# A change to a kernel

A Trainium2 kernel in raw Bass. Each change is traced through the code before it is run; then its result is given, and at the end why.

## The inputs

The reference program's inputs, by name, type and shape:

~~~text
L0_attn_x: float32 [4, 256, 256]
L0_attn_Wq: float32 [256, 256]
L0_attn_bq: float32 [256]
L0_attn_Wk: float32 [256, 256]
L0_attn_bk: float32 [256]
L0_attn_Wv: float32 [256, 256]
L0_attn_bv: float32 [256]
L0_attn_Wo: float32 [256, 256]
L0_attn_bo: float32 [256]
L0_ffn_router_weight: float32 [64, 256]
L0_ffn_gate_up_proj: float32 [64, 256, 192]
L0_ffn_down_proj: float32 [64, 96, 256]
L0_c: float32 [4, 256]
L0_wmod: float32 [256, 1536]
~~~

## The kernel

This version passes the check below. Parts that the changes do not touch are left out, as marked.

~~~python
import concourse.bass as bass
from concourse import mybir
from contextlib import ExitStack
def adaln_moe_program(nc, x, wqkvT, bias, woT, routerT, gate_up, down, cond, wmod,
                      rope, consts, token_ids, out):
    FP32, BF16, FP16 = mybir.dt.float32, mybir.dt.bfloat16, mybir.dt.float16
    I32, U32 = mybir.dt.int32, mybir.dt.uint32
    ACT, ALU, AX = mybir.ActivationFunctionType, mybir.AluOpType, mybir.AxisListType
    B, S, H = x.shape
    P = 128
    TPB = S // P
    HC = H // P
    NH = 16
    D = H // NH
    E, _, GU = gate_up.shape
    I = GU // 2
    K = 8
    CAP = 128
    TOK = B * S
    SLOTS = E * CAP
    ROW = H + 4
    NACC = 4
    ACCROWS = TOK + CAP
    EW = HC * (GU + 1) + H
    EARLY = 32
    GRP = 8
    SCALE = 1.0 / float(D) ** 0.5
    EPS = 1e-5
    FAR = -3.0e38
    BIGSLOT = 2 * SLOTS
    slot_rows = nc.dram_tensor("slot_rows", [SLOTS, ROW], FP32, kind="Internal").ap()
    sums = [nc.dram_tensor(f"sum{a}", [ACCROWS, H], FP32, kind="Internal").ap() for a in range(NACC)]
    BY_POOL = 1
    LAST = GRP
    mod_dram = nc.dram_tensor("mod_rows", [B, 6 * H], FP32, kind="Internal").ap()
    ctx = ExitStack()
    with ctx:
        def sb(name, shape, dt=FP32):
            return ctx.enter_context(nc.sbuf_tensor(name, shape, dt))
        def sem(name):
            return ctx.enter_context(nc.semaphore(name))
        arena = sb("arena", [P, E * EW])
# ... lines 43 to 51 left out
        NXE = 8
# ... lines 53 to 79 left out
        SC = TPB * S - P
# ... lines 81 to 97 left out
        h2T = scratch([HC, S])
        mod_sb = scratch([6 * H], parts=B)
        before = region(arena, EARLY * EW, EARLY * EW + 2 * 4 * SC)
        wmod_sb = before([HC, 6 * H])
        at = EARLY * EW + 2 * 4 * SC + TPB * NH * 32
        before = region(arena, at, at + NH * S)
        bias_p = before([3, P], BF16, parts=4 * H // P)
        at += NH * S // 2 + HC * S + TPB * H + (TPB + 1) * 2 * H + TPB * NH * 4 * D
        before = region(arena, at, at + 8 * H)
        bias_f = before([2, P], parts=4 * H // P)
        at += 2 * 512
        before = region(arena, at, at + 4 * H)
        mod_t = before([2, 2, H], parts=B)
        early = region(stage, 0, stage.shape[1])
        rope_sb = sb("rope_sb", [P, TPB, 2, D])
# ... lines 113 to 123 left out
        condT = sb("condT", [P, 4, HC, B])
        modT = sb("modT", [P, 4, B])
        stats = sb("stats", [P, B * TPB, 6])
        mv1 = sb("mv1", [P, B * TPB, 2])
# ... lines 128 to 145 left out
        bank = [ctx.enter_context(nc.psum_tensor(f"bank{i}", [P, 512], FP32)) for i in range(8)]
        bank16 = [b[:, :].bitcast(FP16) for b in bank]
        bankb = [b[:, :].bitcast(BF16) for b in bank]
        s_c = sem("consts_loaded")
        s_m = sem("wmod_loaded")
        s_x0 = sem("first_x_loaded")
        s_x = sem("x_loaded")
        s_w2 = sem("wo_and_router_loaded")
        s_w = sem("attn_weights_loaded")
        s_bias = sem("bias_loaded")
        s_b3 = sem("bias3_moved")
        s_md = sem("mod_stored")
        s_mb = sem("mod_broadcast")
        s_ew = sem("early_experts_loaded")
        s_lw = [sem(f"late_experts_loaded{n}") for n in range(3)]
        s_fill = sem("slots_filled")
        s_zero = sem("zero_row_ready")
        vch = sem("vector_chain")
        ach = sem("scalar_chain")
        gch = sem("gpsimd_chain")
        g_csts = sem("consts_converted")
        g_zv = sem("v_zeroed")
        s_ct = sem("cond_loaded")
        s_m0 = sem("wmod_front_loaded")
        a_tanh = sem("tanh_cond")
        v_silu = sem("silu_ready")
        p_mod = sem("mod_in_banks")
        a_mod = sem("mod_rows_copied")
        v_mod = sem("mod_ready")
        p_modT = sem("modT_in_bank")
        v_modT = sem("modT_ready")
        g_bias = sem("bias_split")
        v_var1 = sem("variance1_ready")
        a_rs1 = sem("rstd1_guess")
        v_xn = sem("xn_ready")
        p_xnT = sem("xnT_in_bank")
        a_h1T = sem("h1T_ready")
        p_qkv = sem("qkv_in_banks")
        v_rope = sem("rope_ready")
        a_hi = sem("high_parts_ready")
        v_split = sem("split_ready")
        a_vaug = sem("v_ready")
        p_qkT = sem("qkT_in_banks")
        v_qT = sem("qT_ready")
        a_kT = sem("kT_ready")
        p_s1 = sem("scores_for_max")
        v_max = sem("max_taken")
        v_neg = sem("neg_max_split")
        p_negT = sem("neg_max_T")
        a_negT = sem("neg_max_T_ready")
        p_s2 = sem("scoresT_in_bank")
        a_exp = sem("probs_ready")
        p_pv = sem("pv_done")
        a_att = sem("att_copied")
        p_attq = sem("att_token_major")
        v_att = sem("att_normalised")
        p_attT = sem("attT_in_bank")
        a_attT = sem("attT_ready")
        p_o = sem("o_proj_done")
# ... lines 205 to 242 left out
        def sum_of(e):
            return e % NACC if e < E - LAST else e % 2
        def adds_before(e, a):
            return sum(1 for n in range(e) if sum_of(n) == a)
        ALL = range(TPB)
        chunks = [(g, 0, 4, 0) for g in range(4)] + [(g, i0, 2, 1) for g in range(4) for i0 in (0, 2)]
        def back_bank(what, alt):
            return bank[{"attT": (6, 3), "o": (7, 1), "h2T": (0, 2), "router": (7, 1)}[what][alt]]
        def tiles(ts):
            return slice(ts[0], ts[-1] + 1)
        def rope_part(t, n):
            return (rope1[:, t, n * H:(n + 1) * H].rearrange("p (h o d) -> p h o d", h=NH, o=1)
                    .broadcast_to([P, NH, 2, D]))
        block = ctx.enter_context(nc.Block())
        def linker(eng, chain):
            n = [0]
            def link(ins):
                n[0] += 1
                ins.then_inc(chain, 1)
                eng.wait_ge(chain, n[0])
            def clear():
                eng.sem_clear(chain)
                n[0] = 0
            return link, clear
        @block.sync
        def _(sp):
# ... lines 269 to 271 left out
            sp.dma_start(bias_f[:, 0, :], bias).then_inc(s_bias, 16)
            sp.dma_start(x_sb[:, 0:TPB, :], xr[:, 0:TPB, :]).then_inc(s_x0, 16)
            sp.dma_start(wmod_sb[:, :, 0:2 * H], wm[:, :, 0:2 * H]).then_inc(s_m0, 16)
            sp.dma_start(cst[:, :], consts).then_inc(s_c, 16)
            sp.dma_start(tok[:, :], token_ids).then_inc(s_c, 16)
            sp.dma_start(rope_sb[:, :, :, :], rope.rearrange("(t p) a d -> p t a d", p=P)).then_inc(s_c, 16)
            sp.wait_ge(g_bias, 1)
            for third in range(3):
                sp.dma_start(bias3[third:third + 1, :].rearrange("c (k n) -> c k n", n=P),
                             bias_p[:, third, :]).then_inc(s_b3, 16)
            sp.dma_start(wqkv_sb, wqkvT.rearrange("(k p) n -> p k n", p=P)).then_inc(s_w, 16)
            sp.dma_start(x_sb[:, TPB:, :], xr[:, TPB:, :]).then_inc(s_x, 16)
            sp.dma_start(wmod_sb[:, :, 2 * H:], wm[:, :, 2 * H:]).then_inc(s_m, 16)
            sp.dma_start(wo_sb, woT.rearrange("(k p) n -> p k n", p=P)).then_inc(s_w2, 16)
            sp.dma_start(router_sb[:, :, :], routerT.rearrange("(k p) n -> p k n", p=P)).then_inc(s_w2, 16)
            def load_experts(e0, n, s):
                some = bass.ds(e0, n)
                for k in range(HC):
                    sp.dma_start(expert_w[:, some, k * (GU + 1):k * (GU + 1) + GU],
                                 gate_up[some, k * P:(k + 1) * P, :].rearrange("e p f -> p e f")).then_inc(s, 16)
                sp.dma_start(expert_w[0:I, some, HC * (GU + 1):EW],
                             down[some, :, :].rearrange("e i h -> i e h")).then_inc(s, 16)
            sp.wait_ge(s_zero, 1)
            def fill_slots(n):
                sp.dma_start(slot_rows[n * 1024:(n + 1) * 1024, :].rearrange("(e c) r -> c e r", c=CAP),
                             zero_row[:, None, :].broadcast_to([P, 8, ROW])).then_inc(s_fill, 16)
            for n in range(2):
                fill_slots(n)
            sp.wait_ge(v_mod, 1)
            sp.dma_start(mod_dram[:, 2 * H:], mod_sb[:, 2 * H:]).then_inc(s_md, 16)
            sp.wait_ge(s_md, 16)
            sp.dma_start(modB, mod_dram[None, :, 2 * H:5 * H].broadcast_to([P, B, 3 * H])).then_inc(s_mb, 16)
            sp.dma_start(gbB[:, :, :], mod_dram[None, :, 5 * H:6 * H].broadcast_to([P, B, H])).then_inc(s_mb, 16)
            for n in range(2, 8):
                fill_slots(n)
            for a in range(NACC):
                sp.dma_start(sums[a].rearrange("(n p) h -> p n h", p=P),
                             zero_row[:, None, 0:H].broadcast_to([P, ACCROWS // P, H])).then_inc(s_fill, 16)
            for e0 in range(0, EARLY, GRP):
                load_experts(e0, GRP, s_ew)
            sp.wait_ge(v_slot, B * TPB)
            load_experts(EARLY, GRP, s_lw[0])
            sp.wait_ge(g_scat, 16 * K * B * TPB)
            def load_slots(i, j, first):
                e = GRP * i + j
                if not first:
                    sp.wait_ge(v_meta, e - GRP + 1)
                    sp.wait_ge(p_xeT, e - GRP + 1)
                sp.dma_start(xe[:, j, :], slot_rows.rearrange("(e c) r -> c e r", c=CAP)[:, e, :]).then_inc(xe_ld[j], 16)
            for j in range(GRP):
                load_slots(0, j, True)
            def load_eight(i, s, first_expert, every):
                for j in range(GRP):
                    load_slots(i, j, False)
                    if s is not None and j % every == 0:
                        load_experts(first_expert + 2 * j // every, 2, s)
            load_eight(1, s_lw[1], EARLY + GRP, 2)
# ... lines 329 to 346 left out
            sp.wait_ge(s_out, 16 * B)
        @block.gpsimd
        def _(pool):
            link, clear = linker(pool, gch)
            nc.gpsimd.memset(ones3, 1.0)
            pool.wait_ge(s_bias, 16)
            link(nc.gpsimd.tensor_copy(bias_p[:, 0, :], bias_f[:, 0, :]))
            link(nc.gpsimd.tensor_tensor(bias_f[:, 1, :], bias_f[:, 0, :], bias_p[:, 0, :], ALU.subtract))
            link(nc.gpsimd.tensor_copy(bias_p[:, 1, :], bias_f[:, 1, :]))
            link(nc.gpsimd.tensor_tensor(bias_f[:, 0, :], bias_f[:, 1, :], bias_p[:, 1, :], ALU.subtract))
            nc.gpsimd.tensor_copy(bias_p[:, 2, :], bias_f[:, 0, :]).then_inc(g_bias, 1)
            link(nc.gpsimd.memset(zero_row[:, :], 0.0))
            pool.wait_ge(s_c, 48)
            nc.gpsimd.tensor_copy(zero_row[:, H + 2:H + 3].bitcast(I32), tok[:, B * TPB:B * TPB + 1]).then_inc(s_zero, 1)
            def fresh_rows(b):
                nc.gpsimd.memset(rows[:, :, H + 3:H + 4], 0.0)
                nc.gpsimd.tensor_copy(rows[:, :, H + 2:H + 3].bitcast(I32),
                                      tok[:, TPB * b:TPB * (b + 1)].rearrange("p (t o) -> p t o", o=1)).then_inc(g_free, 1)
            fresh_rows(0)
            nc.gpsimd.tensor_copy(ident16, ident)
            nc.gpsimd.memset(v_aug, 0.0).then_inc(g_zv, 1)
            pool.wait_ge(g_zv, 1)
            nc.gpsimd.memset(v_aug[:, :, :, D:D + 1], 1.0)
            nc.gpsimd.tensor_copy(identb, ident)
            nc.gpsimd.tensor_copy(maskb, cst[:, P:2 * P]).then_inc(g_csts, 1)
            nc.gpsimd.tensor_copy(maskTb, cst[:, 2 * P:3 * P])
            nc.gpsimd.tensor_copy(prefixb, cst[:, 3 * P:4 * P])
            nc.gpsimd.tensor_copy(pickb[:, :, :], cst[:, 4 * P:4 * P + NH, None].broadcast_to([P, NH, P])).then_inc(g_csts, 1)
            pool.wait_ge(s_w2, 32)
            def router_columns(e0, e1):
                for k in range(HC):
                    c = k * (GU + 1) + GU
                    nc.gpsimd.tensor_copy(expert_w[:, e0:e1, c:c + 1],
                                          router_sb[:, k, e0:e1].rearrange("p (e o) -> p e o", o=1)).then_inc(g_rcol, 1)
            router_columns(0, EARLY)
            pool.wait_ge(s_fill, 16 * (8 + NACC))
            def scatter(b):
                src, idx = rows, slot_idx
                pool.wait_ge(g_free, b + 1)
                if b < B - 1:
                    pool.wait_ge(v_slot, TPB * (b + 1))
                    nc.gpsimd.tensor_copy(sent_idx[:, :, :], slot_idx[:, :, :])
                    nc.gpsimd.tensor_copy(sent[:, :, :], rows[:, :, :]).then_inc(g_sent, 1)
                    pool.wait_ge(g_sent, b + 1)
                    fresh_rows(b + 1)
                    src, idx = sent, sent_idx
                for t in range(TPB):
                    pool.wait_ge(v_slot, TPB * b + t + 1)
                    for k in range(K):
                        pool.indirect_dma_start(
                            slot_rows, bass.IndirectOffsetOnAxis(ap=idx[:, t, k:k + 1], axis=0),
                            src[:, t, :], None, bounds_check=SLOTS - 1, oob_is_err=False).then_inc(g_scat, 16)
            for b in range(B):
                scatter(b)
                pool.wait_ge(g_scat, 16 * K * (b + 1) * TPB)
            router_columns(EARLY, E)
            def add_expert(e):
                a, j = sum_of(e), e % GRP
                pool.wait_ge(v_ye, e + 1)
                if adds_before(e, a):
                    pool.wait_ge(added[a], 16 * adds_before(e, a))
                pool.indirect_dma_start(
                    sums[a], bass.IndirectOffsetOnAxis(ap=meta[:, j, 2:3].bitcast(U32), axis=0),
                    ye[:, j % NACC, :], None, bounds_check=ACCROWS - 1, oob_is_err=True,
                    compute_op=ALU.add).then_inc(added[a], 16)
            for e in range(E):
                add_expert(e)
            ts = slice(TPB * BY_POOL, TPB * BY_POOL + TPB)
            s0, s1 = part[:, 0, BY_POOL, 0, :, :], part[:, 0, BY_POOL, 1, :, :]
            gb = gbB[:, BY_POOL:BY_POOL + 1, :].broadcast_to([P, TPB, H])
            pool.wait_ge(v_pair, 1)
            pool.wait_ge(sum_ld[0][BY_POOL], 32)
            clear()
            link(nc.gpsimd.tensor_tensor(s0, s0, s1, ALU.add))
            link(nc.gpsimd.tensor_tensor(s0, s0, gb, ALU.mult))
            nc.gpsimd.tensor_tensor(x_sb[:, ts, :], x_sb[:, ts, :], s0, ALU.add).then_inc(g_out, 1)
        @block.scalar
        def _(act):
            link, clear = linker(act, ach)
            act.wait_ge(s_ct, 16)
            nc.scalar.activation(condT[:, 1, :, :], condT[:, 0, :, :], ACT.Tanh, scale=0.5).then_inc(a_tanh, 1)
            nc.scalar.preload_act_table_set("natural_log_exp_and_others")
            def rstd_guess(rs):
                link(nc.scalar.activation(rs[:, 1, :], rs[:, 0, :], ACT.Ln))
                return nc.scalar.activation(rs[:, 2, :], rs[:, 1, :], ACT.Exp, scale=-0.5)
            act.wait_ge(v_var1, 1)
            rstd_guess(rs1[:, :, 0:TPB]).then_inc(a_rs1, 1)
            act.wait_ge(v_modT, 1)
            def front(it):
                act.wait_ge(p_xnT, it + 1)
                for k in range(HC):
                    nc.scalar.activation(h1T[:, k, :], bank[3][:, k * S:(k + 1) * S], ACT.Identity,
                                         bias=modT[:, k, bass.ts(it, 1)], scale=modT[:, 2 + k, bass.ts(it, 1)]).then_inc(a_h1T, 1)
            def high(it, t):
                act.wait_ge(v_rope, TPB * it + t + 1)
                nc.scalar.activation(q_split[:, t, :, 0:2, :], rope_part(t, 0), ACT.Copy).then_inc(a_hi, 1)
                nc.scalar.activation(k_split[:, t, :, 0::2, :], rope_part(t, 1), ACT.Copy).then_inc(a_hi, 1)
            def softmax(b, it):
                n = 0
                for g in range(4):
                    if g >= 2:
                        act.wait_ge(p_pv, 4 * b + g - 1)
                    for part in range(3):
                        act.wait_ge(p_s2, 12 * b + n + 1)
                        dst = probT[:, g % 2, part * 512:(part + 1) * 512]
                        nc.scalar.activation(dst, bank[4 + n % 3][:, :], ACT.Exp, scale=SCALE).then_inc(a_exp, 1)
                        n += 1
                    if it is not None and g in (1, 2):
                        high(it, g - 1)
                    if g >= 2:
                        half = g - 2
                        act.wait_ge(p_pv, 4 * b + 2 * half + 2)
                        nc.scalar.activation(att_sb[:, half, :], bank[7][:, :], ACT.Copy).then_inc(a_att, 1)
            def v_copy(it):
                act.wait_ge(p_qkv, TPB * (it + 1))
                nc.scalar.activation(v_aug[:, :, :, 0:D], bank[3][:, :].rearrange("p (t h d) -> p t h d", t=TPB, h=NH),
                                     ACT.Copy).then_inc(a_vaug, 1)
            def k_copy(it, t):
                act.wait_ge(p_qkT, 4 * it + 2 * t + 2)
                src = bank16[(0, 3)[t]].rearrange("p (g q) -> p g q", q=P)
                nc.scalar.activation(kT[:, :, t * P:(t + 1) * P], src, ACT.Copy).then_inc(a_kT, 1)
            def att_copy(ts, n, alt):
                act.wait_ge(p_attT, n)
                q = slice(ts[0] * P, (ts[-1] + 1) * P)
                nc.scalar.activation(attT[:, :, q], back_bank("attT", alt)[:, :].rearrange("p (k q) -> p k q", k=HC)[:, :, q],
                                     ACT.Copy).then_inc(a_attT, 1)
            def rstd(ts, n):
                act.wait_ge(v_x2, n)
                rstd_guess(rs2[:, :, tiles(ts)]).then_inc(a_rs2, 1)
            def h2_copy(ts, n, alt):
                act.wait_ge(p_h2T, n)
                q = slice(ts[0] * P, (ts[-1] + 1) * P)
                nc.scalar.activation(h2T[:, :, q], back_bank("h2T", alt)[:, :].rearrange("p (k q) -> p k q", k=HC)[:, :, q],
                                     ACT.Copy).then_inc(a_h2T, 1)
            def exp_sums(ts, n):
                act.wait_ge(v_top, n)
                for t in ts:
                    nc.scalar.activation(exp8[:, t, :], top8[:, t, :], ACT.Exp, bias=rows[:, t, H:H + 1],
                                         accum_out=sum8[:, t:t + 1]).then_inc(a_sum, 1)
            def negs(it):
                act.wait_ge(p_negT, it + 1)
                nc.scalar.activation(negT, bankb[0][:, 0:S], ACT.Copy).then_inc(a_negT, 1)
            front(0)
            act.wait_ge(v_var1, 2)
            rstd_guess(rs1[:, :, TPB:2 * TPB]).then_inc(a_rs1, 1)
            high(0, 0)
            high(0, 1)
            act.wait_ge(p_mod, 1)
            for n in range(1, 3):
                nc.scalar.activation(mod_sb[:, n * 512:(n + 1) * 512], bank[5 + n][0:B, :], ACT.Copy).then_inc(a_mod, 1)
            act.wait_ge(g_csts, 1)
            v_copy(0)
            k_copy(0, 0)
            k_copy(0, 1)
            front(1)
            act.wait_ge(v_var1, 3)
            rstd_guess(rs1[:, :, 2 * TPB:]).then_inc(a_rs1, 1)
            negs(0)
            def one_round(it, more):
                softmax(it - 1, it)
                v_copy(it)
                k_copy(it, 0)
                att_copy(ALL, it, 0)
                k_copy(it, 1)
                if more:
                    front(it + 1)
                rstd(ALL, it)
                h2_copy(ALL, it, 0)
                exp_sums(ALL, it)
                negs(it)
            with act.Fori(1, B - 1) as it:
                clear()
                one_round(it, True)
            clear()
            one_round(B - 1, False)
            softmax(B - 1, None)
            for t in ALL:
                att_copy((t,), B + t, t)
            rstd((0,), B)
            h2_copy((0,), B, 0)
            rstd((1,), B + 1)
            exp_sums((0,), B)
            h2_copy((1,), B + 1, 1)
            exp_sums((1,), B + 1)
            nc.scalar.preload_act_table_set("exp_and_others")
            def expert_steps(i, j, first, last):
# ... lines 533 to 563 left out
        def _(pe):
            mm = nc.tensor.matmul
            def keep_warm(n, idle=bank[0]):
                for _ in range(n):
                    mm(idle[:, :], onesb, onesb[:, None, :].broadcast_to([P, 4, P]), start=True, stop=True)
# ... lines 569 to 579 left out
            def mod_rows():
                pe.wait_ge(s_m, 16)
                for n in range(1, 3):
                    for k in range(HC):
                        last = mm(bank[5 + n][0:B, :], condT[:, 3, k, :], wmod_sb[:, k, n * 512:(n + 1) * 512],
                                  start=k == 0, stop=k == HC - 1)
                last.then_inc(p_mod, 1)
            def front(it):
                if not isinstance(it, int) or it > 0:
                    pe.wait_ge(a_kT, TPB * it)
                pe.wait_ge(v_xn, it + 1)
                for t in range(TPB):
                    for k in range(HC):
                        last = nc.tensor.transpose(bank[3][:, k * S + t * P:k * S + (t + 1) * P],
                                                   xn[:, t, k * P:(k + 1) * P], ident)
                last.then_inc(p_xnT, 1)
            def qkv(it, t, what=(0, 1)):
                pe.wait_ge(a_h1T, HC * (it + 1))
                for n in what:
                    dst, c0, c1 = ((bank[1 + t][:, :], 0, 2 * H), (bank[3][:, t * H:(t + 1) * H], 2 * H, 3 * H))[n]
                    for k in range(HC):
                        mm(dst, h1T[:, k, t * P:(t + 1) * P], wqkv_sb[:, k, c0:c1], start=k == 0, stop=False)
                    last = mm(dst, ones3, bias3[:, c0:c1], start=False, stop=True)
                if 1 in what:
                    last.then_inc(p_qkv, 1)
            def split_transposes(it, t):
                pe.wait_ge(v_split, TPB * it + t + 1)
                if t == 1:
                    pe.wait_ge(a_vaug, it + 1)
                for src, bk in ((q_split, (1, 2)[t]), (k_split, (0, 3)[t])):
                    flat = src[:, t, :, :, :].rearrange("p h a c -> p (h a c)")
                    for g in range(NH // 2):
                        last = nc.tensor.transpose(bank16[bk][:, g * P:(g + 1) * P], flat[:, g * P:(g + 1) * P], ident16)
                    last.then_inc(p_qkT, 1)
            def scores_for_max(it, n0, n1, b):
                for n in range(n0, n1):
                    g, i0, nh, qt = chunks[n]
                    if n in (0, 4):
                        pe.wait_ge(v_qT, TPB * it + qt + 1)
                        pe.wait_ge(a_kT, TPB * it + qt + 1)
                    r = slice(row0[g], row0[g] + 64)
                    heads = groups[g][i0:i0 + nh]
                    bk = bank[4 + n % 3]
                    if n >= 3:
                        pe.wait_ge(v_max, 12 * it + n - 2)
                    elif b is None and n == 2:
                        pe.wait_ge(v_mod, 1)
                    w = (qt + 1) * P
                    view = bk[:, 0:len(heads) * w].rearrange("p (h k) -> p h k", k=w)
                    mm(view[:, :, w - P:w], identb, maskb[:, None, :].broadcast_to([P, len(heads), P]),
                       start=True, stop=False, skip_group_check=True)
                    for i, h in enumerate(heads):
                        last = mm(view[:, i, :], qT[r, h // 2, qt * P:(qt + 1) * P], kT[r, h // 2, 0:w],
                                  start=False, stop=i == len(heads) - 1, skip_group_check=True)
                    last.then_inc(p_s1, 1)
            def neg_transposes(it):
                pe.wait_ge(v_neg, it + 1)
                for t in range(TPB):
                    last = nc.tensor.transpose(bankb[0][:, t * P:(t + 1) * P],
                                               neg2[:, t, :, :, :].rearrange("p a c h -> p (a c h)"), identb)
                last.then_inc(p_negT, 1)
            def attend(b):
                pe.wait_ge(a_negT, b + 1)
                n = 0
                def pv(g):
                    if g == 0:
                        pe.wait_ge(v_rank, b + 1)
                    pe.wait_ge(a_exp, 12 * b + 3 * g + 3)
                    if g == 2:
                        pe.wait_ge(a_att, 2 * b + 1)
                    for kt in range(TPB):
                        for i, h in enumerate(groups[g]):
                            c = (g % 2) * S
                            src = (probT[:, g % 2, i * S:(i + 1) * S] if kt == 0 else
                                   probT[:, g % 2, 4 * S + i * P:4 * S + (i + 1) * P])
# ... lines 655 to 678 left out
            def att_transposes(b):
                pe.wait_ge(a_att, 2 * b + 2)
                for t in range(TPB):
                    for g in range(4):
                        last = nc.tensor.transpose(bank[4 + t][:, g * P:(g + 1) * P],
                                                   att_sb[:, g // 2, (g % 2) * S + t * P:(g % 2) * S + (t + 1) * P], ident)
                    last.then_inc(p_attq, 1)
            def out_transposes(b, ts, alt):
                for t in ts:
                    pe.wait_ge(v_att, TPB * b + t + 1)
                    for k in range(HC):
                        last = nc.tensor.transpose(back_bank("attT", alt)[:, k * S + t * P:k * S + (t + 1) * P],
                                                   att_tok[:, t, k * P:(k + 1) * P], ident)
                last.then_inc(p_attT, 1)
            def o_proj(ts, n, alt):
                pe.wait_ge(a_attT, n)
                for t in ts:
                    dst = back_bank("o", alt)[:, t * H:(t + 1) * H]
                    for k in range(HC):
                        mm(dst, attT[:, k, t * P:(t + 1) * P], wo_sb[:, k, :], start=k == 0, stop=False)
                    last = mm(dst, ones3, bias3[:, 3 * H:4 * H], start=False, stop=True)
                last.then_inc(p_o, 1)
            def h2_transposes(ts, n, alt):
                pe.wait_ge(v_h2, n)
                for t in ts:
                    for k in range(HC):
                        last = nc.tensor.transpose(back_bank("h2T", alt)[:, k * S + t * P:k * S + (t + 1) * P],
                                                   rows[:, t, k * P:(k + 1) * P], ident)
                last.then_inc(p_h2T, 1)
            def router(ts, n, alt):
                pe.wait_ge(a_h2T, n)
                for t in ts:
                    for k in range(HC):
                        last = mm(back_bank("router", alt)[:, t * E:(t + 1) * E], h2T[:, k, t * P:(t + 1) * P],
                                  router_sb[:, k, :], start=k == 0, stop=k == HC - 1)
                last.then_inc(p_log, 1)
            def ranks(ts, n, alt):
                pe.wait_ge(v_sel, n)
                for t in ts:
                    dst = back_bank("router", alt)[:, 256 + t * E:256 + (t + 1) * E]
                    mm(dst, prefixb, sel[:, t, :], start=True, stop=False)
                    last = mm(dst, onesb, seen[:, t, :], start=False, stop=True)
                last.then_inc(p_cum, 1)
            def one_round(it, more):
                b = it - 1
                attend(b)
                split_transposes(it, 0)
                att_transposes(b)
                split_transposes(it, 1)
                out_transposes(b, ALL, 0)
                scores_for_max(it, 0, 2, b)
                o_proj(ALL, it, 0)
                scores_for_max(it, 2, 5, b)
                if more:
                    front(it + 1)
                    keep_warm(4)
                    qkv(it + 1, 0)
                else:
                    keep_warm(12)
                scores_for_max(it, 5, 7, b)
                keep_warm(2)
                h2_transposes(ALL, it, 0)
                scores_for_max(it, 7, 8, b)
                router(ALL, it, 0)
                scores_for_max(it, 8, 11, b)
                if more:
                    qkv(it + 1, 1, (0,))
                else:
                    keep_warm(6)
                ranks(ALL, it, 0)
                scores_for_max(it, 11, 12, b)
                if more:
                    qkv(it + 1, 1, (1,))
                keep_warm(4 if more else 8)
                neg_transposes(it)
                keep_warm(3, bank[4])
            front(0)
            keep_warm(10)
            pe.wait_ge(s_w, 16)
            pe.wait_ge(s_b3, 48)
            qkv(0, 0)
            qkv(0, 1)
            mod_rows()
            keep_warm(4)
            pe.wait_ge(s_w2, 32)
            pe.wait_ge(g_csts, 1)
            split_transposes(0, 0)
            split_transposes(0, 1)
            scores_for_max(0, 0, 3, None)
            front(1)
            scores_for_max(0, 3, 6, None)
            qkv(1, 0)
            scores_for_max(0, 6, 12, None)
            qkv(1, 1)
            pe.wait_ge(g_csts, 2)
            neg_transposes(0)
            with pe.Fori(1, B - 1) as it:
                one_round(it, True)
            one_round(B - 1, False)
            attend(B - 1)
            att_transposes(B - 1)
            for t in ALL:
                out_transposes(B - 1, (t,), t)
                o_proj((t,), B + t, t)
            for t in ALL:
                keep_warm(4)
                h2_transposes((t,), B + t, t)
                router((t,), B + t, t)
                ranks((t,), B + t, t)
            pe.wait_ge(v_slot, TPB * B)
            pe.wait_ge(g_scat, 16 * K * B * TPB)
            keep_warm(7)
            pe.wait_ge(g_rcol, HC)
            pe.wait_ge(s_ew, 16 * 3 * EARLY // GRP)
            def expert_steps(i, j, first, last_):
                s = GRP * i + j
                if not last_:
                    pe.wait_ge(xe_ld[j], 16 * i + 16)
                    if not (first and j < 2):
                        pe.wait_ge(a_xeT, s - 1)
                    for k in range(HC):
# ... lines 800 to 837 left out
            with pe.Fori(EARLY // GRP + half, E // GRP) as i:
                for j in range(GRP):
                    expert_steps(i, j, False, False)
            for j in range(3):
                expert_steps(E // GRP, j, False, True)
        @block.vector
        def _(dve):
            link, clear = linker(dve, vch)
            V = nc.vector
            V.memset(onesb, 1.0).then_inc(v_ones, 1)
            dve.wait_ge(a_tanh, 1)
            link(V.scalar_tensor_tensor(condT[:, 2, :, :], condT[:, 1, :, :], 1.0, condT[:, 0, :, :], ALU.add, ALU.mult))
            V.tensor_scalar(condT[:, 3, :, :], condT[:, 2, :, :], 0.5, None, ALU.mult).then_inc(v_silu, 1)
            def statistics(n0, n1):
                for n in range(n0, n1):
                    link(V.bn_stats(stats[:, n, :], x_sb[:, n, :]))
                for n in range(n0, n1):
                    link(V.bn_aggr(mv1[:, n, :], stats[:, n, :]))
                V.tensor_scalar(rs1[:, 0, n0:n1], mv1[:, n0:n1, 1], EPS, None, ALU.add).then_inc(v_var1, 1)
            def refine(rs):
                link(V.scalar_tensor_tensor(rs[:, 1, :], rs[:, 2, :], -0.5, rs[:, 2, :], ALU.mult, ALU.mult))
                link(V.tensor_tensor(rs[:, 1, :], rs[:, 1, :], rs[:, 0, :], ALU.mult))
                link(V.scalar_tensor_tensor(rs[:, 3, :], rs[:, 1, :], 1.5, rs[:, 2, :], ALU.add, ALU.mult))
            dve.wait_ge(s_x0, 16)
            statistics(0, TPB)
            dve.wait_ge(p_modT, 1)
            modv = bank[4][:, 0:4 * B].rearrange("p (n b) -> p n b", b=B)
            link(V.tensor_copy(modT[:, 0:2, :], modv[:, 0:2, :]))
            V.tensor_scalar(modT[:, 2:4, :], modv[:, 2:4, :], 1.0, None, ALU.add).then_inc(v_modT, 1)
            dve.wait_ge(a_rs1, 1)
            refine(rs1[:, :, 0:TPB])
            def modulation_rows():
                dve.wait_ge(a_mod, 2)
                link(V.tensor_scalar(mod_sb[:, 4 * H:5 * H], mod_sb[:, 4 * H:5 * H], 1.0, None, ALU.add))
                g = mod_sb[:, 2 * H:].rearrange("p (n h) -> p n h", h=H)[:, 0::3, :]
                link(V.tensor_scalar(mod_t[:, 0, :, :], g, 0.0, 2.0, ALU.is_ge, ALU.mult))
                link(V.tensor_scalar(mod_t[:, 0, :, :], mod_t[:, 0, :, :], 1.0, None, ALU.subtract))
                link(V.scalar_tensor_tensor(mod_t[:, 1, :, :], g, -1.0, g, ALU.mult, ALU.max))
                V.scalar_tensor_tensor(g, mod_t[:, 1, :, :], 0.25, mod_t[:, 0, :, :], ALU.max, ALU.mult).then_inc(v_mod, 1)
            def normalise(it):
                for t in range(TPB):
                    n = TPB * it + t
                    ins = V.tensor_scalar(xn[:, t, :], x_sb[:, n, :], mv1[:, n, 0:1], rs1[:, 3, bass.ts(n, 1)],
                                          ALU.subtract, ALU.mult)
                    if t == TPB - 1:
                        ins.then_inc(v_xn, 1)
                    else:
                        link(ins)
            def rope_tile(it, t):
                dve.wait_ge(p_qkv, TPB * it + t + 1)
                qk = bank[1 + t][:, :]
                pairs = qk.rearrange("p (m i two) -> p m i two", i=D // 2, two=2)
                r2 = rope2.rearrange("p (m i two) -> p m i two", i=D // 2, two=2)
                heads = 2 * NH
                cos = rope_sb[:, t, 0, None, :].broadcast_to([P, heads, D])
                sin = rope_sb[:, t, 1, :].rearrange("p (i two) -> p i two", two=2)
                link(V.tensor_tensor(rope1[:, t, :].rearrange("p (m d) -> p m d", d=D),
                                     qk.rearrange("p (m d) -> p m d", d=D), cos, ALU.mult))
                for o in range(2):
                    link(V.tensor_tensor(r2[:, :, :, o], pairs[:, :, :, 1 - o],
                                         sin[:, None, :, o].broadcast_to([P, heads, D // 2]), ALU.mult))
                V.tensor_tensor(rope1[:, t, :], rope1[:, t, :], rope2, ALU.add).then_inc(v_rope, 1)
                dve.wait_ge(v_rope, TPB * it + t + 1)
            def low(it, t):
                dve.wait_ge(a_hi, 2 * (TPB * it + t + 1))
                link(V.tensor_tensor(q_split[:, t, :, 2:4, :], rope_part(t, 0), q_split[:, t, :, 0:2, :], ALU.subtract))
                V.tensor_tensor(k_split[:, t, :, 1::2, :], rope_part(t, 1), k_split[:, t, :, 0::2, :],
                                ALU.subtract).then_inc(v_split, 1)
            def q_copy(it, t):
                dve.wait_ge(p_qkT, 4 * it + 2 * t + 1)
                src = bank16[(1, 2)[t]].rearrange("p (g q) -> p g q", q=P)
                V.tensor_copy(qT[:, :, t * P:(t + 1) * P], src).then_inc(v_qT, 1)
            def maxima(it, n0, n1):
                for n in range(n0, n1):
                    g, i0, nh, qt = chunks[n]
                    par, half = g // 2, g % 2
                    dve.wait_ge(p_s1, 12 * it + n + 1)
                    w = (qt + 1) * P
                    src = bank[4 + n % 3][:, 0:nh * w].rearrange("p (h k) -> p h k", k=w)
                    h0 = par + 8 * half + 2 * i0
                    V.tensor_reduce(rmax[:, qt, h0:h0 + 2 * nh - 1:2], src, AX.X, ALU.max).then_inc(v_max, 1)
            def split_maxima(it):
                dve.wait_ge(v_max, 12 * (it + 1))
                neg = negr[:, :, None, :].broadcast_to([P, TPB, 2, NH])
                link(V.tensor_scalar(negr[:, :, :], rmax[:, :, :], -1.0, None, ALU.mult))
                link(V.tensor_copy(neg2[:, :, :, 0, :], neg))
                V.tensor_tensor(neg2[:, :, :, 1, :], neg, neg2[:, :, :, 0, :], ALU.subtract).then_inc(v_neg, 1)
            def attention_out(b):
                for t in range(TPB):
                    dve.wait_ge(p_attq, TPB * b + t + 1)
                    src = bank[4 + t][:, :].rearrange("p (m c) -> p m c", c=32)
                    link(V.reciprocal(rden[:, t, :], src[:, :, D]))
                    dst = att_tok[:, t, :].rearrange("p (m par d) -> p par m d", par=2, d=D)
                    V.tensor_tensor(dst, src[:, :, 0:D].rearrange("p (par m) d -> p par m d", par=2),
                                    rden[:, t, :].rearrange("p (par m o) -> p par m o", par=2, o=1).broadcast_to([P, 2, NH // 2, D]),
                                    ALU.mult).then_inc(v_att, 1)
            def residual(b, ts, n, alt):
                dve.wait_ge(p_o, n)
# ... lines 936 to 938 left out
                link(V.tensor_tensor(r2[:, for_all, :], back_bank("o", alt)[:, :].rearrange("p (t h) -> p t h", t=TPB)[:, for_all, :],
                                     mrow(b, 0, ts), ALU.mult))
                link(V.tensor_tensor(xb, xb, r2[:, for_all, :], ALU.add))
                for t in ts:
                    link(V.bn_stats(stats[:, t, :], x_sb[:, TPB * b + t, :]))
                for t in ts:
                    link(V.bn_aggr(mv2[:, t, :], stats[:, t, :]))
                V.tensor_scalar(rs2[:, 0, for_all], mv2[:, for_all, 1], EPS, None, ALU.add).then_inc(v_x2, 1)
            def hidden_rows(b, ts, n):
                a = tiles(ts)
                dve.wait_ge(g_free, b + 1)
                dve.wait_ge(a_rs2, n)
                refine(rs2[:, :, a])
                for t in ts:
                    link(V.tensor_scalar(r2[:, t, :], x_sb[:, TPB * b + t, :], mv2[:, t, 0:1], rs2[:, 3, t:t + 1],
                                         ALU.subtract, ALU.mult))
                link(V.tensor_tensor(r2[:, a, :], r2[:, a, :], mrow(b, 2, ts), ALU.mult))
                V.tensor_tensor(rows[:, a, 0:H], r2[:, a, :], mrow(b, 1, ts), ALU.add).then_inc(v_h2, 1)
            def picks(ts, n, alt):
                a = tiles(ts)
                dve.wait_ge(p_log, n)
                link(V.tensor_copy(logit[:, a, :], back_bank("router", alt)[:, 0:TPB * E].rearrange("p (t e) -> p t e", t=TPB)[:, a, :]))
                for t in ts:
                    link(V.max(top8[:, t, :], logit[:, t, :]))
                V.tensor_scalar(rows[:, a, H:H + 1], top8[:, a, 0:1], -1.0, None, ALU.mult).then_inc(v_top, 1)
                for t in ts:
                    link(V.match_replace(logit_rep[:, t, :], top8[:, t, :], logit[:, t, :], FAR))
                last = V.tensor_tensor(sel[:, a, :], logit[:, a, :], logit_rep[:, a, :], ALU.not_equal)
                for t in ts:
                    if t + 1 < TPB:
                        link(last)
                        last = V.tensor_tensor(seen[:, t + 1, :], seen[:, t, :], sel[:, t, :], ALU.add)
                last.then_inc(v_sel, 1)
                dve.wait_ge(v_sel, n)
            def slots(b, ts, n, alt):
                a = tiles(ts)
                dve.wait_ge(p_cum, n)
                rank = back_bank("router", alt)[:, 256:256 + TPB * E].rearrange("p (t e) -> p t e", t=TPB)[:, a, :]
                link(V.scalar_tensor_tensor(code[:, 0, a, :], rank, float(CAP), sel[:, a, :], ALU.is_le, ALU.mult))
                base = cst[:, None, 4 * P + NH:4 * P + NH + E].broadcast_to([P, len(ts), E])
                V.scalar_tensor_tensor(code[:, 1, a, :], rank, -1.0, base, ALU.mult, ALU.add).then_inc(v_rank, 1)
                dve.wait_ge(v_rank, n + 1)
                link(V.tensor_tensor(code[:, 0, a, :], code[:, 0, a, :], code[:, 1, a, :], ALU.mult))
                if len(ts) == TPB:
                    link(V.tensor_tensor(seen[:, 0, :], seen[:, TPB - 1, :], sel[:, TPB - 1, :], ALU.add))
                for t in ts:
                    link(V.max(code8[:, t, :], code[:, 0, t, :]))
                dve.wait_ge(a_sum, TPB * b + ts[-1] + 1)
                link(V.reciprocal(rows[:, a, H + 1], sum8[:, a]))
                for t in ts:
                    V.tensor_scalar(slot_idx[:, t, :], code8[:, t, :], -1.0, float(BIGSLOT), ALU.mult, ALU.add).then_inc(v_slot, 1)
            def n_chain():
                return chain_count[0]
            chain_count = [0]
            plain_link, plain_clear = link, clear
            def link(ins):
                chain_count[0] += 1
                plain_link(ins)
            def clear():
                chain_count[0] = 0
                plain_clear()
            r2 = rope2.rearrange("p (t h) -> p t h", t=TPB)
            def mrow(b, n, ts):
                return modB[:, bass.ts(b, 1), n * H:(n + 1) * H].broadcast_to([P, len(ts), H])
            normalise(0)
            V.memset(seen[:, :, :], 0.0).then_inc(v_rank, 1)
            dve.wait_ge(v_rank, 1)
            link(V.memset(neg2[:, :, :, :, :], 0.0))
            dve.wait_ge(s_c, 48)
            dve.wait_ge(s_x, 16)
            statistics(TPB, 2 * TPB)
            dve.wait_ge(a_rs1, 2)
            refine(rs1[:, :, TPB:2 * TPB])
            rope_tile(0, 0)
            rope_tile(0, 1)
            low(0, 0)
            low(0, 1)
            normalise(1)
            q_copy(0, 0)
            q_copy(0, 1)
            maxima(0, 0, 2)
            modulation_rows()
            maxima(0, 2, 6)
            statistics(2 * TPB, B * TPB)
            maxima(0, 6, 12)
            dve.wait_ge(a_rs1, 3)
            refine(rs1[:, :, 2 * TPB:])
            split_maxima(0)
            def one_round(it, more):
                b = it - 1
                rope_tile(it, 0)
                rope_tile(it, 1)
                low(it, 0)
                low(it, 1)
                if more:
                    normalise(it + 1)
                q_copy(it, 0)
                attention_out(b)
                q_copy(it, 1)
                maxima(it, 0, 2)
                residual(b, ALL, it, 0)
                maxima(it, 2, 4)
                hidden_rows(b, ALL, it)
                maxima(it, 4, 8)
                picks(ALL, it, 0)
                maxima(it, 8, 12)
                split_maxima(it)
                slots(b, ALL, it, 0)
            with dve.Fori(1, B - 1) as it:
                clear()
                one_round(it, True)
            clear()
            one_round(B - 1, False)
            clear()
            attention_out(B - 1)
            residual(B - 1, (0,), B, 0)
# ... lines 1055 to 1061 left out
            def expert_steps(i, j, first, last_):
# ... lines 1063 to 1068 left out
                if not (first and j < 1) and not (last_ and j > 0):
# ... lines 1070 to 1072 left out
                    if not (first and j < 3):
                        dve.wait_ge(p_hidT, s - 2)
                    link(V.scalar_tensor_tensor(hid0[:, q % 2, :], tanhg[:, q % 2, :], 1.0, gu[:, 0:I], ALU.add, ALU.mult))
                    V.scalar_tensor_tensor(hid[:, q % 2, :], hid0[:, q % 2, :], 0.5, gu[:, I:GU],
                                           ALU.mult, ALU.mult).then_inc(v_hid, 1)
                if not (first and j < 3):
                    q = (j - 3) % GRP
# ... lines 1080 to 1087 left out
                    V.tensor_scalar(ye[:, q % NACC, :], bank[6 + q % 2][:, 0:H], gatew[:, q:q + 1], meta[:, q, 1:2],
                                    ALU.mult, ALU.mult).then_inc(v_ye, 1)
            clear()
            for j in range(GRP):
                expert_steps(0, j, True, False)
            with dve.Fori(1, E // GRP - 1) as i:
                clear()
                for j in range(GRP):
                    expert_steps(i, j, False, False)
            clear()
            def gated(b, pair):
                dve.wait_ge(sum_ld[pair][b], 32)
                ts = slice(TPB * b, TPB * b + TPB)
                s0, s1 = part[:, pair, b, 0, :, :], part[:, pair, b, 1, :, :]
                link(V.tensor_tensor(s0, s0, s1, ALU.add))
                link(V.tensor_tensor(s0, s0, gbB[:, b:b + 1, :].broadcast_to([P, TPB, H]), ALU.mult))
                return V.tensor_tensor(x_sb[:, ts, :], x_sb[:, ts, :], s0, ALU.add)
            for j in range(GRP):
                expert_steps(E // GRP - 1, j, False, False)
# ... lines 1107 to 1115 left out
def kernel(**inputs):
# ... lines 1117 to 1121 left out
    B, S, H = a["attn_x"].shape
    D, P, E, CAP = 16, 128, a["ffn_router_weight"].shape[0], 128
# ... lines 1124 to 1155 left out
    args = [nc.dram_tensor(f"in_{n}", v.shape, mybir.dt.from_np(v.dtype), kind="ExternalInput").ap()
            for n, v in arrays.items()]
    args.append(nc.dram_tensor("out_y", (B, S, H), mybir.dt.float32, kind="ExternalOutput").ap())
# ... lines 1159 to 1162 left out
~~~

## The check

Each version is built for the chip and then run in the instruction-level simulator with its race detector on. The run must end, and the outputs must be finite and agree with the reference within bounds. A version can fail by a data race, a semaphore race, a deadlock, NaN or inf, wrong values, a read of memory that it has not written, or a refusal by the build. The simulator fills memory that was never written with NaN and refuses most reads of bytes that still belong to an earlier tile. The race detector takes semaphore waits and drains, with what follows from them, as order. Queue order serves between TensorE's matmuls and transposes, except in the row-tile case below; on another engine it does not order a compute instruction's write after an earlier compute instruction's read, whatever the distance. It also counts as data races, when nothing orders them, two engines on one PSUM bank and 32-partition quadrant, reads included; two matmuls from different row tiles of one tiling mode into one bank and quadrant; and two Pool instructions in which different Q7 cores both read or both write the same 16 partitions, the cores being counted from each operand's start partition. A wait on an engine's compute instruction covers its earlier compute instructions. Most reads of SBUF or PSUM bytes last written under another tensor's name are refused, padding included.

## Change 1, to the kernel above

~~~diff
--- before.py
+++ after.py
@@ -171,9 +171,9 @@
         v_silu = sem("silu_ready")
         p_mod = sem("mod_in_banks")
         a_mod = sem("mod_rows_copied")
-        v_mod = sem("mod_ready")
+        g_mod = sem("mod_ready")
         p_modT = sem("modT_in_bank")
-        v_modT = sem("modT_ready")
+        g_modT = sem("modT_ready")
         g_bias = sem("bias_split")
         v_var1 = sem("variance1_ready")
         a_rs1 = sem("rstd1_guess")
@@ -297,7 +297,7 @@
                              zero_row[:, None, :].broadcast_to([P, 8, ROW])).then_inc(s_fill, 16)
             for n in range(2):
                 fill_slots(n)
-            sp.wait_ge(v_mod, 1)
+            sp.wait_ge(g_mod, 1)
             sp.dma_start(mod_dram[:, 2 * H:], mod_sb[:, 2 * H:]).then_inc(s_md, 16)
             sp.wait_ge(s_md, 16)
             sp.dma_start(modB, mod_dram[None, :, 2 * H:5 * H].broadcast_to([P, B, 3 * H])).then_inc(s_mb, 16)
@@ -379,6 +379,16 @@
                     nc.gpsimd.tensor_copy(expert_w[:, e0:e1, c:c + 1],
                                           router_sb[:, k, e0:e1].rearrange("p (e o) -> p e o", o=1)).then_inc(g_rcol, 1)
             router_columns(0, EARLY)
+            pool.wait_ge(a_mod, 2)
+            clear()
+            nc.gpsimd.tensor_scalar(mod_sb[:, 4 * H:5 * H], mod_sb[:, 4 * H:5 * H], 1.0, None, ALU.add)
+            g = mod_sb[:, 2 * H:].rearrange("p (n h) -> p n h", h=H)[:, 0::3, :]
+            sign, size = mod_t[:, 0, :, :], mod_t[:, 1, :, :]
+            link(nc.gpsimd.tensor_scalar(sign, g, 0.0, 2.0, ALU.is_ge, ALU.mult))
+            link(nc.gpsimd.tensor_scalar(sign, sign, 1.0, None, ALU.subtract))
+            link(nc.gpsimd.tensor_tensor(size, g, sign, ALU.mult))
+            link(nc.gpsimd.tensor_scalar(size, size, 0.25, None, ALU.max))
+            nc.gpsimd.tensor_tensor(g, size, sign, ALU.mult).then_inc(g_mod, 1)
             pool.wait_ge(s_fill, 16 * (8 + NACC))
             def scatter(b):
                 src, idx = rows, slot_idx
@@ -431,7 +441,7 @@
                 return nc.scalar.activation(rs[:, 2, :], rs[:, 1, :], ACT.Exp, scale=-0.5)
             act.wait_ge(v_var1, 1)
             rstd_guess(rs1[:, :, 0:TPB]).then_inc(a_rs1, 1)
-            act.wait_ge(v_modT, 1)
+            act.wait_ge(g_modT, 1)
             def front(it):
                 act.wait_ge(p_xnT, it + 1)
                 for k in range(HC):
@@ -499,9 +509,9 @@
             k_copy(0, 0)
             k_copy(0, 1)
             front(1)
+            negs(0)
             act.wait_ge(v_var1, 3)
             rstd_guess(rs1[:, :, 2 * TPB:]).then_inc(a_rs1, 1)
-            negs(0)
             def one_round(it, more):
                 softmax(it - 1, it)
                 v_copy(it)
@@ -623,7 +633,7 @@
                     if n >= 3:
                         pe.wait_ge(v_max, 12 * it + n - 2)
                     elif b is None and n == 2:
-                        pe.wait_ge(v_mod, 1)
+                        pe.wait_ge(a_mod, 2)
                     w = (qt + 1) * P
                     view = bk[:, 0:len(heads) * w].rearrange("p (h k) -> p h k", k=w)
                     mm(view[:, :, w - P:w], identb, maskb[:, None, :].broadcast_to([P, len(heads), P]),
@@ -768,7 +778,8 @@
             front(1)
             scores_for_max(0, 3, 6, None)
             qkv(1, 0)
-            scores_for_max(0, 6, 12, None)
+            scores_for_max(0, 6, 9, None)
+            scores_for_max(0, 9, 12, None)
             qkv(1, 1)
             pe.wait_ge(g_csts, 2)
             neg_transposes(0)
@@ -863,17 +874,9 @@
             dve.wait_ge(p_modT, 1)
             modv = bank[4][:, 0:4 * B].rearrange("p (n b) -> p n b", b=B)
             link(V.tensor_copy(modT[:, 0:2, :], modv[:, 0:2, :]))
-            V.tensor_scalar(modT[:, 2:4, :], modv[:, 2:4, :], 1.0, None, ALU.add).then_inc(v_modT, 1)
+            V.tensor_scalar(modT[:, 2:4, :], modv[:, 2:4, :], 1.0, None, ALU.add).then_inc(g_modT, 1)
             dve.wait_ge(a_rs1, 1)
             refine(rs1[:, :, 0:TPB])
-            def modulation_rows():
-                dve.wait_ge(a_mod, 2)
-                link(V.tensor_scalar(mod_sb[:, 4 * H:5 * H], mod_sb[:, 4 * H:5 * H], 1.0, None, ALU.add))
-                g = mod_sb[:, 2 * H:].rearrange("p (n h) -> p n h", h=H)[:, 0::3, :]
-                link(V.tensor_scalar(mod_t[:, 0, :, :], g, 0.0, 2.0, ALU.is_ge, ALU.mult))
-                link(V.tensor_scalar(mod_t[:, 0, :, :], mod_t[:, 0, :, :], 1.0, None, ALU.subtract))
-                link(V.scalar_tensor_tensor(mod_t[:, 1, :, :], g, -1.0, g, ALU.mult, ALU.max))
-                V.scalar_tensor_tensor(g, mod_t[:, 1, :, :], 0.25, mod_t[:, 0, :, :], ALU.max, ALU.mult).then_inc(v_mod, 1)
             def normalise(it):
                 for t in range(TPB):
                     n = TPB * it + t
@@ -1016,14 +1019,13 @@
             normalise(1)
             q_copy(0, 0)
             q_copy(0, 1)
-            maxima(0, 0, 2)
-            modulation_rows()
-            maxima(0, 2, 6)
+            maxima(0, 0, 4)
+            maxima(0, 4, 6)
+            maxima(0, 6, 12)
+            split_maxima(0)
             statistics(2 * TPB, B * TPB)
-            maxima(0, 6, 12)
             dve.wait_ge(a_rs1, 3)
             refine(rs1[:, :, 2 * TPB:])
-            split_maxima(0)
             def one_round(it, more):
                 b = it - 1
                 rope_tile(it, 0)
~~~

### Trace

1. The diff in its order.
- `v_mod` and `v_modT` become `g_mod` and `g_modT`. SP's `v_mod` wait becomes `g_mod`.
- Pool, after `router_columns(0, EARLY)`: a wait on `a_mod`, a clear of `gch`, and six instructions on `mod_sb` and `mod_t`, the last incrementing `g_mod`.
- ACT: the wait on `modT` is renamed, and `negs(0)` moves ahead of the third `rstd_guess`.
- PE: `scores_for_max` at n = 2 waits `a_mod` 2 instead of `v_mod` 1. The range 6..12 is split at 9.
- DVE: the increment on `modT` is renamed, `modulation_rows` is removed, the maxima are regrouped, and `split_maxima(0)` moves ahead of the last `statistics`.

2. The renames. `g_modT` is incremented once by `V.tensor_scalar(modT[:, 2:4, :], ...).then_inc(g_modT, 1)` and ACT waits for 1. Only the name differs, and the producer is still DVE. No printed line still uses `v_mod` or `v_modT`. SP's `sp.wait_ge(g_mod, 1)` is met by the last Pool instruction alone.

3. Does the Pool block read written bytes? The line `P = 128` is printed, and `probT` with `part * 512` for three parts gives 4·SC = 1536, so SC = 384, S = 256, TPB = 2. The packing of `wmod_sb` ([HC, 6H] in 2·4·SC = 3072 words) gives H = 256, HC = 2, D = 16. ACT writes `mod_sb[:, n * 512:(n + 1) * 512]` for n = 1, 2, which is words 512..1535, that is 2H..6H. `pool.wait_ge(a_mod, 2)` covers both. Every word the block reads from `mod_sb` has been written.

4. Hazards inside the block. The first `tensor_scalar` on 4H:5H has no link. `g` takes sections 0 and 3 of `mod_sb[:, 2H:]`, namely 2H:3H and 5H:6H, so it is disjoint from 4H:5H. The following four instructions are linked, each waiting for its own increment. The last one reads `size` and `sign` and rewrites `g`, after every reader of `g` has been waited for. SP's wait on `g_mod` covers the unlinked first instruction, because a wait on an engine's compute instruction covers its earlier compute instructions. Nothing is open here.

5. Values. `sign` = 2·(g ≥ 0) − 1 is ±1. `size` = g·sign = |g|, then max with 0.25, and the product restores the sign. The removed form took max(−g, g), then max with 0.25, times the same sign. The results agree. All operands are fp32 SBUF views, with no PSUM operand, so the rule that GpSimd cannot touch PSUM, from the Trainium skill's page "PSUM — Partial Sum Buffer", is kept.

6. The clear of `gch`. Before it there are five links: four on the bias and one on `zero_row`. Each waits for its count before the next instruction issues. The clear follows count 5 fully reached. Four more links follow, all waited for, before the final `clear()`. No increment is left loose.

7. The PE wait at n = 2. `bk = bank[4 + 2 % 3]` is bank 6. Rows of the modulation sit in banks 6 and 7 and are read by two ACT copies, each incrementing `a_mod`. At 2 both reads are finished, so the PE write to bank 6 is ordered. The old wait went through DVE for no further PSUM reason.

8. Can anything block? PE's `neg_transposes(0)` follows `qkv(1, 1)`, which needs `a_h1T` = 4 from ACT's `front(1)`, placed before `negs(0)`. `split_maxima(0)` needs `v_max` 12, produced just ahead of it. ACT's `negs(0)` therefore completes, then waits for `v_var1` 3, which DVE raises in `statistics(2 * TPB, B * TPB)` without needing ACT. DVE next waits for `a_rs1` 3. SP waits for `g_mod` after two fills, and Pool reaches its block needing only `s_w2`, `s_c`, `s_bias` and `a_mod`, all issued or produced earlier. The wait `s_fill` follows the block. No cycle appears.

9. The moved `statistics` writes `stats`, `mv1` and `rs1[:, 0, 4:]`. `normalise(2)` in round 1 reads them after `refine`, linked on DVE. That holds.

10. Whose bytes are those of `mod_t`? It is an overlay: `before = region(arena, at, at + 4 * H)`. The scratch declarations are left out, but the increments of `at` name their sizes in words:
- 3072 for `probT`, TPB·NH·32 = 1024 for `v_aug`;
- NH·S//2 = 2048 for `qT` and `kT` in fp16;
- HC·S = 512 for `h1T`, TPB·H = 512 for `xn`, 3·2H = 1536 for `rope1` and `rope2`;
- TPB·NH·4·D = 2048 for `q_split` and `k_split`.

At that point `bias_f` is laid over 8H = 2048 words, then `at += 2 * 512`, which is the size of `att_sb` ([2, 512]). The next 4H = 1024 words carry `mod_t` ([2, 2, H] = 1024). The round buffers not yet placed before `h2T` are `att_tok` (TPB·H = 512) and `attT` (HC·S = 512), which fill exactly that range. So `mod_t` most plausibly shares partitions 0..B−1 of `att_tok` and `attT`.

11. Is Pool's use of `mod_t` ordered before round 1 overwrites it? Formerly DVE used `mod_t` before `maxima(0, 2, 6)`, and its later increments carried that order. Now the only signal after Pool's accesses is `g_mod`, and only SP waits on it. SP's path leads through `s_md` to `s_mb`.
 - DVE in round 1, it = 1, b = 0: `rope_tile`, `low`, `normalise(2)`, `q_copy`, then `attention_out(0)`. It waits `p_attq` ≥ 1 and writes `att_tok[:, 0, :]`.
 - `p_attq` comes from PE's `att_transposes(0)`, which waits `a_att` 2. ACT's copies wait `p_pv`. PE's printed waits in `attend(0)` are `a_negT` 1, `v_rank` 1, `a_exp` and `a_att`.
 - `a_negT` leads to `p_negT`, `v_neg`, `v_max`, and scores n = 2 now stop at `a_mod` 2, which comes before Pool's block starts.

12. Could another Pool signal close it? `g_csts` and `g_free` 1 precede the block. `g_sent` and `g_scat` follow it, but their waiters come after round 1's `attention_out`. `g_rcol` is waited for only by the expert stage. The load of `modB` can gate `residual(0)` (its first lines are left out), yet DVE issues `residual` after `attention_out(0)`. ACT's `att_copy(ALL, 1, 0)` writes `attT` upon `p_attT` and also precedes `residual`. Part of `attend` is left out, but none of its printed waits reaches Pool.

13. Does Pool's usual earliness help? No. Being early in time is not an order, and the block also sits behind `s_w2` and sixteen-bit-free column copies: `router_columns(0, EARLY)` only adds HC = 2 instructions. The detector counts semaphore order, so the write of `att_tok` or `attT` stays unordered with Pool's accesses of `mod_t`.

14. Weighing. Arithmetic, port legality, PSUM reuse, clears and progress hold. The fault met is the cross-engine reuse of the `mod_t` bytes in round 1: Pool reads and writes them, DVE or ACT writes them, and nothing lies between. The values would probably still agree. The remaining doubt is the layout behind the left-out scratch lines, though the offsets add up exactly. The forecast is a data race in SBUF.

Verdict before the run: it fails with a data race (chance of passing: 13 in 100).

### Result

The version failed with a data race.

~~~text
RaceCondition: Single-core race (core 0)
WRITE(arena) without proper synchronization with prior op READ(arena) which is Pool instruction #31, but this WRITE is only synchronized with Pool instructions through #23.
Prior Instruction I-476 :  PL TensorTensor wait:S[gpsimd_chain]>=4 out=[dt.float32@arena_set+39488:[[41088, 4], [768, 2], [1, 256]]] in=[dt.float32@arena_set+32832:[[41088, 4], [1, 512]], dt.float32@arena_set+32320:[[41088, 4], [1, 512]]] op=AluOpType.mult  update:S[mod_ready]++1
Current Instruction I-3830 : DVE TensorTensor wait:S[vector_chain]>=10 out=[dt.float32@arena_set+32320:[[41088, 128], [16, 2], [32, 8], [1, 16]]] in=[dt.float32@bank4_set:[[512, 128], [32, 16], [1, 16]], dt.float32@rden_set:[[32, 128], [1, 16], [0, 16]]] op=AluOpType.mult  update:S[att_normalised]++1
~~~

## Trying a fix

Step 11 found it: I-476 reads `sign` at 32320, where I-3830 (`attention_out`, `att_normalised`) writes `att_tok`; DVE knows Pool only through #23, not #31. DVE needs `g_mod` before round 1; ACT's `attT` write likely follows through `v_att` and `p_attT`.

~~~diff
--- before.py
+++ after.py
@@ -1027,4 +1027,5 @@
             dve.wait_ge(a_rs1, 3)
             refine(rs1[:, :, 2 * TPB:])
+            dve.wait_ge(g_mod, 1)
             def one_round(it, more):
                 b = it - 1
~~~

The last Pool instruction of the block raises `g_mod`, so DVE's wait covers every access to `mod_t` before any `att_tok` write, in the loop and after it. Pool's block needs `a_mod`, `s_w2` and earlier loads, none of which waits for DVE's new stop, so no cycle appears. The count stays at 1 and no bytes are added. A second fault behind left-out lines remains possible, but the printed orders around `mod_sb` and the banks hold. Chance of passing: 90 in 100.

The patched version passed the check.

The run bears out that one DVE wait orders the later accesses to the bytes of `att_tok` after Pool's block; the patched version was not run on a chip. It cures the fault and keeps the work on Pool. It gives up the overlap of that block with DVE's round 1 work ahead of `attention_out(0)`, since the wait stands before `rope_tile(1, 0)`. That `attT` shares bytes with `mod_t` remains a guess at left-out scratch lines. No other printed place needs mending.

## Why change 1 failed

The deciding rule comes from the check: accesses of two engines to the same bytes, at least one of them a write, need an order that semaphore waits or drains make. The Trainium skill's page "Trainium Architecture — The Big Picture" likewise says that engines synchronise only through semaphores. Before the change `modulation_rows` ran on DVE itself, and DVE's later waits covered its last reader of `mod_t`. A chip has no such order either, so a late Pool could read or overwrite attention data. Whether the timing lets that happen was not run.

The trace in hindsight. Steps 10 to 12 decided it, and the message and the pass of the patched version bear out their conclusion about `att_tok`.

Step 8 is false in "needing only `s_w2`, `s_c`, `s_bias` and `a_mod`": Pool also waits on `g_zv` and on its own chain, both met by Pool itself, so there is still no cycle.

Step 9 is false in "reads them": `normalise(2)` reads `mv1` and `rs1[:, 3]`, not `stats` or `rs1[:, 0, 4:]`. `bn_aggr` reads `stats`; ACT's `rstd_guess` and DVE's `refine` read the other. The order still holds.

Step 11 is false in "the only signal after Pool's accesses is `g_mod`": `g_sent`, `g_free` 2 and `g_scat` follow too, as step 12 partly says. Pool raises them only after a wait on `v_slot`, which DVE first increments in `slots` of round 1, after `attention_out(0)`.

Step 12 is false in "none of its printed waits reaches Pool": `a_negT` leads back to `pe.wait_ge(g_csts, 2)`, but that increment precedes the block, so the conclusion stands.

Step 10 is false in "`bias_f` is laid over 8H = 2048 words": the region spans 8H words, but `bias_f` is declared `[2, P]`, which is 256. The address of `mod_t` comes from the increments of `at`, so it does not change.

Step 10 rested on left-out scratch lines; the message's address settles the `att_tok` part, while the `attT` overlap stays unshown. Step 12 also rested on the partly left-out `attend`, which the message settles.

To carry over. When work on bytes that are reused later moves to another engine, follow the order from its completion to every engine that next writes those bytes or reads what the work wrote. A waiter elsewhere, here SP, gives that engine no order unless a chain of waits or drains reaches it first.
